# Group-normalised eight-head attention, then RMS-scaled single-head attention, over eight batches

A Trainium2 kernel in raw Bass, and a series of changes to it. Each change is traced through the code, then its result is given.

The kernel runs a batch body eight times on five engine queues; each queue holds its own program, ordered against the others only by counting semaphores. TensorE fills two alternating PSUM tiles, `big[0]` and `big[1]`, in the order listed in `BIG`, and `released` makes it wait for the reader of the entry two places back. ScalarE writes the high part of each split operand and the exponentials, VectorE writes most of the low parts, the row maxima and the reciprocals, and GpSimd normalises rows, adds the head outputs and writes the low parts of the first three pairs of them. The first layer takes 64 score steps for 16 units, with the transposes and value products of a unit following `LAG` steps behind through `PT` and `ops`. The second layer reuses the same buffers as units 16 and 17, and SyncE stores the result from `X`.

## The inputs

The reference program's inputs, by name, type and shape:

~~~text
x: float32 [8, 512, 32, 32]
L0_conv_gn1_scale: float32 [512]
L0_conv_gn1_bias: float32 [512]
L0_conv_w_qkv: float32 [1536, 512]
L0_conv_b_qkv: float32 [1536]
L0_conv_w_proj: float32 [512, 512]
L0_conv_b_proj: float32 [512]
L0_conv_gn2_scale: float32 [512]
L0_conv_gn2_bias: float32 [512]
L1_conv_v_qkv: float32 [1536, 512]
L1_conv_g_qkv: float32 [1536]
L1_conv_v_out: float32 [512, 512]
L1_conv_g_out: float32 [512]
~~~

## The kernel

This version passes the check below. Parts that the changes do not touch are left out, as marked.

~~~python
import concourse.bass as bass
from concourse import mybir
from contextlib import ExitStack
B, C, N = 8, 512, 1024
HEADS = 8
CH = C // HEADS
P = 128
KB = C // P
NT = N // P
HALF = 512
PAIRS = HEADS // 2
UNITS0 = HEADS * 2
UNITS = UNITS0 + 2
STEPS0 = 4 * UNITS0
GN_EPS = 1e-5
RMS_EPS = 1e-4
RES = 2.0 ** -0.5
f32 = mybir.dt.float32
f32r = mybir.dt.float32r
ACT = mybir.ActivationFunctionType
ALU = mybir.AluOpType
AX = mybir.AxisListType
QK_STEPS = (5, 7, 9, 11)
def qk_part(step):
    if step % 16 in QK_STEPS and step < STEPS0 - 16:
        return 4 * (step // 16 + 1) + QK_STEPS.index(step % 16)
    return None
def a_parts(step):
    return [divmod(i, 2) for i, at in enumerate(A_STEPS) if at == step]
def last_values(step):
    return {0: NT - 2, 3: NT - 1}.get(step)
A_STEPS = (47, 49, 51, 53, 57, 60)
BIG = [("qk", j) for j in range(4)] + [("v", i) for i in range(3)]
for _step in range(STEPS0):
    if qk_part(_step) is not None:
        BIG.append(("qk", qk_part(_step)))
    BIG.append(("s", _step))
BIG += [("proj", k) for k in range(KB)] + [("gna", 0), ("gnb", 0)] + [("g", k) for k in range(KB)]
BIG += [("y", 0), ("y", 1), ("y", 2), ("y", 3), ("u", 0), ("u", 1), ("u", 2), ("r", 0)]
BIG += [("u", s) for s in range(3, NT)] + [("s1", t) for t in range(5)]
BIG += [("gna", 1), ("s1", 5), ("gnb", 1), ("s1", 6), ("s1", 7)]
NBIG = len(BIG)
assert NBIG % 2 == 0
HI = [key for key in BIG if key[0] in ("v", "qk", "y", "u")]
BIG_LAST = [key for key in BIG if key not in (("gna", 1), ("gnb", 1))]
SETUP_BIG = 3 * KB
BIG_BASE = SETUP_BIG
DVE_LINKS = 16
SCALE0 = float(CH) ** -0.5
SCALE1 = float(C) ** -0.5
XC_PARTS = [(0, slice(0, HALF)), (0, slice(HALF, N))] + [(k, slice(0, N)) for k in range(1, KB)]
LAG = 5
KEEP_CLOCK = 20
CREDIT = 1
def build(nc, x, wv_t, wp_t, wqk_t, v_qkv, v_out, wo_t, vecs, consts, out):
    ctx = ExitStack()
    with ctx:
        def sb(name, shape, dt=f32):
            return ctx.enter_context(nc.sbuf_tensor(name, shape, dt))
        def ps(name, cols):
            return ctx.enter_context(nc.psum_tensor(name, [P, cols], f32))
        def sem(name):
            return ctx.enter_context(nc.semaphore(name))
        d_wv = nc.dram_tensor("d_wv", [P, 4096], f32)
        d_wp = nc.dram_tensor("d_wp", [P, 4096], f32)
        d_qk = nc.dram_tensor("d_qk", [PAIRS, P, 2048], f32)
        d_g = nc.dram_tensor("d_g", [P, 4096], f32)
        d_m = nc.dram_tensor("d_m", [P, 4096], f32)
        d_u = nc.dram_tensor("d_u", [P, 4096], f32)
        X = sb("X", [P, KB, N])
        XA = sb("XA", [P, KB, N])
        HH = sb("HH", [P, KB, N], f32r)
        HL = sb("HL", [P, KB, N], f32r)
        VT = sb("VT", [P, NT, N], f32r)
        ST = sb("ST", [P, 10, N], f32r)
        PB = sb("PB", [P, 8, N])
        PT = sb("PT", [P, 4, 2, HALF], f32r)
        W = [sb("W0", [P, 4096], f32r), sb("W1", [P, 4096], f32r)]
        RB = sb("RB", [P, N])
# ... lines 80 to 101 left out
        def pt_slot(u, s):
            if u < UNITS0:
                return PT[:, s % 4, :, :]
            if s < 4:
                return PT[:, s, :, :]
            return ST[:, s + 4, :].rearrange("p (h n) -> p h n", h=2) if s < 6 else PT1[:, s - 6, :, :]
        def v_heads(start, stop):
            return VT[:, start:stop, :].rearrange("p t n -> p (t n)").rearrange("p (q x d) -> p q x d", x=4, d=CH)
        def stack(kind, head):
            return ST[:, {"q": 0, "kh": 2, "kl": 4}[kind] + head, :]
        def unstacked(kind, part):
            return ST[:, 6 + 2 * kind + part, :]
        w_full = [w[:, :].rearrange("p (h k n) -> p h k n", h=2, k=KB) for w in W]
        def w_qk(pair):
            w = W[1 if pair < 2 else 0][:, 2048 * (pair % 2):2048 * (pair % 2) + 2048]
            return w.rearrange("p (h k n) -> p h k n", h=2, k=KB)
# ... lines 118 to 197 left out
        def each_batch(eng, body):
            with eng.Fori(0, B - 1) as b:
                body(b, False)
            body(B - 1, True)
        def w1_block(j, start=0, stop=HALF):
            return PB[:, j // 2, HALF * (j % 2) + start:HALF * (j % 2) + stop]
        def qk_part_of(tile, part):
            return tile.rearrange("p (k n) -> p k n", k=KB)[:, :, P * part:P * part + P]
        def wqk_stage(i):
            return XA[:, (2, 3, 0, 1)[i], :]
        def product_stage(i):
            return (ST[:, 4:8, :].rearrange("p a n -> p (a n)"), PT[:, :, :, :].rearrange("p a h n -> p (a h n)"),
                    ST[:, 0:4, :].rearrange("p a n -> p (a n)"))[i]
        def product_parts(i):
            k = i % KB
            if i // KB == 0:
                return [(slice(0, HALF), 1.0)]
            if i // KB == 1:
                return [(slice(0, HALF), SCALE1)]
            return [(slice(P * k, P * k + P), 1.0)] + ([(slice(P * k + P, HALF), 2.0)] if k < KB - 1 else [])
        def big_at(b, key):
            return (BIG_LAST if isinstance(b, int) else BIG).index(key)
        def big_count(b, key):
            return BIG_BASE + b * NBIG + big_at(b, key) + 1
        def hi_count(b, key):
            return b * len(HI) + HI.index(key) + 1
        def own_wait(eng):
            eng.sem_inc(s_waited, 1)
        def src_x(b):
            return x[b].rearrange("(k p) n -> p k n", p=P)
        @block.sync
        def _(sp):
# ... lines 230 to 248 left out
            def store_qk(i, done):
                sp.dma_start(d_qk[i], VT[:, 2 * i:2 * i + 2, :].rearrange("p a n -> p (a n)").bitcast(f32)).then_inc(done, 16)
# ... lines 251 to 280 left out
            def body(b, last):
# ... lines 282 to 312 left out
                if not last:
                    sp.wait_ge(s_big_full, big_count(b, ("y", KB - 1)))
                    own_wait(sp)
                    sp.dma_start(w_qk(0).rearrange("p h k n -> p (h k n)").bitcast(f32), d_qk[0])\
                      .then_inc(ld_qk[0], 16)
                    sp.wait_ge(s_big_full, big_count(b, ("u", NT - 1)))
                    own_wait(sp)
                    sp.dma_start(W[0][:].bitcast(f32), d_wv[:]).then_inc(s_ld_wv, 16)
                for j in range(8):
                    sp.wait_ge(s_y_out, b * 8 + j + 1 + CREDIT)
                    own_wait(sp)
                    c, e = j // 4, j % 4
                    sp.dma_start(out[b].rearrange("(k p) n -> p k n", p=P)[:, e, HALF * c:HALF * c + HALF],
                                 X[:, e, HALF * c:HALF * c + HALF]).then_inc(s_out_done, 16)
            each_batch(sp, body)
            sp.wait_ge(s_out_done, (B * 8 + CREDIT) * 16)
        @block.tensor
        def _(pe):
            mm = nc.tensor.matmul
            def split_product(dst, stat, mov, ks):
                n, i = 3 * len(ks), 0
                for k in ks:
                    for sp_, mp_ in ((0, 0), (0, 1), (1, 0)):
                        last = mm(dst, stat(sp_, k), mov(mp_, k), start=(i == 0), stop=(i == n - 1))
                        i += 1
                return last
            def group_means(n, tile, bias, done):
                pe.wait_ge(s_gn_mean, n)
                last = mm(tile[:, 0:KB], gavg[:], mv[:, :, 0], start=True, stop=bias is None)
                if bias is not None:
                    last = mm(tile[:, 0:KB], gavg[:], bias, start=False, stop=True)
                last.then_inc(done, 1)
            def group_vars(n, tile, done):
                mm(tile[:, 0:KB], gavg[:], mv[:, :, 1], start=True, stop=False)
                pe.wait_ge(s_gn_var, n)
                mm(tile[:, 0:KB], gavg[:], dev, start=False, stop=True).then_inc(done, 1)
            pe.sem_inc(s_o_full, CREDIT)
            pe.wait_ge(s_in_wo, 16)
# ... lines 351 to 378 left out
            def body(b, last_batch):
                def released(key):
                    i = big_at(b, key)
                    if i >= 2:
                        kind, k = (BIG_LAST if last_batch else BIG)[i - 2]
                        reader, per = {"v": (s_v_ready, 5), "qk": (s_nat_ready, 16), "s": (s_exp_done, 72),
                                       "proj": (s_pr_ready, 4), "gna": (s_gn_var, 2), "gnb": (s_gn_veps, 2),
                                       "g": (s_prod_ready, 4), "r": (s_r_ready, 1),
                                       "y": (s_y_ready, 4), "u": (s_vp_ready, 8), "s1": (s_s1_ready, 8)}[kind]
                        pe.wait_ge(reader, b * per + k + (2 if kind in ("gna", "gnb") else 1))
                    return big[i % 2]
                pe.wait_ge(s_hn_ready, b * KB + KB)
                def project_v(i):
                    t = released(("v", i))
                    for s in (2 * i, 2 * i + 1):
                        last = split_product(t[:, HALF * (s % 2):HALF * (s % 2) + HALF],
                                             lambda h, k: (HH, HL)[h][:, k, P * s:P * s + P],
                                             lambda h, k: w_full[0][:, h, k, :], range(KB))
                    last.then_inc(s_big_full, 1)
                def project_last_v(s):
                    if s == NT - 2:
                        pe.wait_ge(s_y_out, b * 8 + CREDIT)
                    split_product(ops[s % 2][:], lambda h, k: (HH, HL)[h][:, k, P * s:P * s + P],
                                  lambda h, k: w_full[0][:, h, k, :], range(KB)).then_inc(s_v_full, 1)
                def project_qk(j):
                    pair, what, half = j // 4, j % 4 // 2, j % 2
                    if j % 4 == 0:
                        pe.wait_ge(ld_qk[pair], b * 16 + 16)
                    t = released(("qk", j))
                    cols = slice(HALF * half, HALF * half + HALF)
                    split_product(t[:, 0:HALF], lambda h, k: w_qk(pair)[:, h, k, P * what:P * what + P],
                                  lambda h, k: (HH, HL)[h][:, k, cols], range(KB)).then_inc(s_big_full, 1)
                def transposes(u, s):
                    n = 8 * u + s
                    if s == 0:
                        pe.wait_ge(s_p_norm, b * 72 + 4 * u + 4)
                    if n >= 2:
                        pe.wait_ge(s_pt_ready, b * 144 + n - 1)
                    for t in range(4):
                        last = nc.tensor.transpose(tps[n % 2][:, P * t:P * t + P],
                                                   PB[:, 4 * (u % 2) + t, P * s:P * s + P], ident[:])
                    last.then_inc(s_t_full, 1)
                def values0(n):
                    u, s = n // 8, n % 8
                    if s == 0:
                        if u == 0:
                            pe.wait_ge(s_v_ready, b * 5 + 5)
                        elif u > 1:
                            pe.wait_ge(s_corr_done, b * 16 + u - 1)
                    pe.wait_ge(s_pt_ready, b * 144 + n + 1)
                    for part in range(2):
                        last = mm(ops[u % 2][:], VT[:, s, P * (u // 2):P * (u // 2) + P], pt_slot(u, s)[:, part, :],
                                  start=(s == 0 and part == 0), stop=(s == 7 and part == 1))
                    if s == 7:
                        last.then_inc(s_o_full, 1)
                def scores0(u, tb):
                    head = u // 2 % 2
                    if tb == 0 and u % 2 == 0:
# ... lines 437 to 445 left out
                for j in range(4):
                    project_qk(j)
                pe.wait_ge(s_ld_wv, b * 16 + 16)
                for i in range(3):
                    project_v(i)
# ... lines 451 to 469 left out
                def project_out(t, o, pairs):
                    for half in range(2):
                        if o == 0 and pairs == [PAIRS - 1]:
                            pe.wait_ge(s_a_hi, b * 8 + 7 + half)
                            pe.wait_ge(s_a_lo_last, b * 2 + 1 + half)
                        cols = slice(HALF * half, HALF * half + HALF)
                        for k in pairs:
                            for i, (wp, ap) in enumerate(((0, 0), (0, 1), (1, 0))):
                                last = mm(t[:, cols], w_full[1][:, wp, k, P * o:P * o + P], (HH, HL)[ap][:, k, cols],
                                          start=(k == 0 and i == 0), stop=(k == PAIRS - 1 and i == 2))
                        if half == 0 and pairs[-1] == PAIRS - 1:
                            last.then_inc(s_proj_half, 1)
                    return last
                tiles = [released(("proj", o)) for o in range(2)]
                for o in range(2):
                    project_out(tiles[o], o, range(PAIRS - 1))
                for o in range(2):
                    project_out(tiles[o], o, [PAIRS - 1]).then_inc(s_big_full, 1)
                for o in (2, 3):
                    project_out(released(("proj", o)), o, range(PAIRS)).then_inc(s_big_full, 1)
                group_means(2 * b + 2, released(("gna", 0)), bp, s_big_full)
                group_vars(2 * b + 2, released(("gnb", 0)), s_big_full)
                pe.wait_ge(s_corr_done, b * 16 + 16)
                for _ in range(KEEP_CLOCK):
                    mm(ops[1][:], VT[:, 0, 0:P], VT[:, 0, 0:HALF], start=True, stop=True)
                def from_x1(kind, k, slot, blocks=range(KB)):
                    t = released((kind, k))
                    for half in range(2):
                        if kind == "g" and (k or half):
                            pe.wait_ge(s_xc_lo, b * len(XC_PARTS) + k + 2)
                        elif kind == "g":
                            pe.wait_ge(s_xc_lo, b * len(XC_PARTS) + 1)
                        cols = slice(HALF * half, HALF * half + HALF)
                        last = split_product(t[:, cols], lambda h, j: w_full[slot][:, h, j, P * k:P * k + P],
                                             lambda h, j: (HH, HL)[h][:, j, cols], blocks)
                    last.then_inc(s_big_full, 1)
                def project_vp(s):
                    t = released(("u", s))
                    split_product(t[:, 0:HALF], lambda h, k: (HH, HL)[h][:, k, P * s:P * s + P],
                                  lambda h, k: w_full[0][:, h, k, :], range(KB)).then_inc(s_big_full, 1)
# ... lines 510 to 515 left out
                t = ops[0]
                pe.wait_ge(s_a_done, b * 16 + 16)
                pe.wait_ge(s_prod_sum, b + 1)
                for s in range(NT):
# ... lines 520 to 534 left out
                def scores1(i):
                    t = released(("s1", i))
                    for half in range(2):
                        cols = slice(HALF * half, HALF * half + HALF)
                        last = split_product(t[:, cols], lambda h, k: ST[:, 4 * h + k, P * i:P * i + P],
                                             lambda h, k: (HH, HL)[h][:, k, cols], range(KB))
                    last.then_inc(s_big_full, 1)
                def values1(c, e, s):
                    use = 4 * c + e
                    if s == 0:
                        if use >= 2:
                            pe.wait_ge(s_y_out, b * 8 + use - 1 + CREDIT)
                    if e < 2:
                        pe.wait_ge(s_pt_ready, b * 144 + 8 * (UNITS0 + c) + s + 1)
                    ptb = pt_slot(UNITS0 + c, s)
                    for i, (vp, pp) in enumerate(((0, 0), (0, 1), (1, 0))):
                        col = HALF * vp + P * e
                        last = mm(ops[use % 2][:], VT[:, s, col:col + P], ptb[:, pp, :],
                                  start=(s == 0 and i == 0), stop=(s == 7 and i == 2))
                    if s == 7:
                        last.then_inc(s_o_full, 1)
                pe.wait_ge(s_y_ready, b * 4 + 4)
                for i in range(4):
                    scores1(i)
                pe.wait_ge(s_vp_ready, b * 8 + 8)
                for c in range(2):
                    for tb in range(4):
                        if c == 0:
                            scores1(4 + tb)
                            if tb == 0 and not last_batch:
                                group_means(2 * b + 3, released(("gna", 1)), None, s_big_full)
                            if tb == 1 and not last_batch:
                                group_vars(2 * b + 3, released(("gnb", 1)), s_big_full)
                        transposes(UNITS0 + c, 2 * tb)
                        transposes(UNITS0 + c, 2 * tb + 1)
                        if tb:
                            for s in (2 * tb - 2, 2 * tb - 1):
                                values1(c, 0, s)
                                values1(c, 1, s)
                    for s in (6, 7):
                        values1(c, 0, s)
                        values1(c, 1, s)
                    for e in (2, 3):
                        for s in range(8):
                            values1(c, e, s)
            each_batch(pe, body)
        @block.scalar
        def _(act):
            act_fn = nc.scalar.activation
            def square_sums(n, src, col):
                if n > 1:
                    act.wait_ge(s_square_sum, n - 1)
                act_fn(RB[:, 0:HALF], src, ACT.Square, accum_out=ssq[:, col:col + 1]).then_inc(s_square_sum, 1)
            def product_hi(i):
                act.wait_ge(s_big_full, i + 1)
                if i == 2 * KB:
                    act.wait_ge(s_const_set, 1)
                for cols, factor in product_parts(i):
                    at = HALF * (i % KB)
                    last = act_fn(product_stage(i // KB)[:, at + cols.start:at + cols.stop], big[i % 2][:, cols],
                                  ACT.Copy, scale=factor)
                last.then_inc(s_prod_hi, 1)
            act.wait_ge(s_in_l1v, 4 * 16)
            for j in range(4):
                square_sums(j + 1, w1_block(8 + j), 8 + j)
            act.wait_ge(s_in_l1, 8 * 16)
            for j in range(8):
                square_sums(j + 5, w1_block(j), j)
                if j == 4:
                    product_hi(0)
            product_hi(1)
            act.wait_ge(s_in_vout, 16)
            for j in range(4):
                square_sums(j + 13, XA[:, j // 2, HALF * (j % 2):HALF * (j % 2 + 1)], 12 + j)
            product_hi(2)
            product_hi(3)
            act.wait_ge(s_in_l0, 32)
            for w, src in ((W[0], X[:, 0:2, :]), (W[1], X[:, 2:4, :])):
                act_fn(w[:, 0:2048], src.rearrange("p a n -> p (a n)"), ACT.Copy).then_inc(s_split_hi, 1)
            act.wait_ge(s_in_qk, 16 * PAIRS)
            for i in range(PAIRS):
                if i % 2 == 0:
# ... lines 617 to 625 left out
            def norm_hi(n):
                for k in range(KB):
                    act.wait_ge(s_hn_f, n * 4 + k + 1)
                    act_fn(HH[:, k, :], XA[:, k, :], ACT.Copy).then_inc(s_hn_hi, 1)
            norm_hi(0)
            product_hi(2 * KB + 2)
            product_hi(2 * KB + 3)
            def body(b, last_batch):
                def full(key):
                    act.wait_ge(s_big_full, big_count(b, key))
                    return big[big_at(b, key) % 2]
                def v_hi(i):
                    t = full(("v", i))
                    act_fn(v_heads(2 * i, 2 * i + 2)[:, :, 0:4:3, :], t[:, :].rearrange("p (q x d) -> p q x d", x=2, d=CH), ACT.Copy)\
                        .then_inc(s_big_hi, 1)
                def last_v_hi(s):
                    act.wait_ge(s_v_full, b * 2 + s - 5)
                    act_fn(v_heads(s, s + 1)[:, :, 0:4:3, :], ops[s % 2][:].rearrange("p (q x d) -> p q x d", x=2, d=CH),
                           ACT.Copy).then_inc(s_v_hi, 1)
                def qk_hi(j):
                    t = full(("qk", j))
                    pair, what, half = j // 4, j % 4 // 2, j % 2
                    if pair:
                        act.wait_ge(s_stack_a, (b * PAIRS + pair) * 96)
                        act.wait_ge(s_stack_b, (b * PAIRS + pair) * 96)
                    act_fn(unstacked(what, 0)[:, HALF * half:HALF * half + HALF], t[:, 0:HALF], ACT.Identity,
                           bias=(bq, bk)[what][:, pair:pair + 1])\
                        .then_inc(s_big_hi, 1)
                def exps(u, tb):
                    t = full(("s", 4 * u + tb))
                    act.wait_ge(s_row_max, b * 64 + 4 * u + tb + 1)
                    i = 4 * (u % 2) + tb
                    act_fn(PB[:, i, :], t[:], ACT.Exp, bias=negmax[:, i:i + 1], accum_out=rowsum[:, i:i + 1])\
                        .then_inc(s_exp_done, 1)
                def pt_hi(u, s):
                    n = 8 * u + s
                    act.wait_ge(s_t_full, b * 144 + n + 1)
                    act_fn(pt_slot(u, s)[:, 0, :], tps[n % 2][:], ACT.Copy).then_inc(s_pt_hi, 1)
                def corr(u):
                    act.wait_ge(s_o_full, b * 24 + u + 1 + CREDIT)
                    if u:
                        act.wait_ge(s_a_done, b * 16 + u)
                    lo, to = ((64, 0), (0, 64))[u // 2 % 2]
                    act_fn(RB[to:to + 64, 0:HALF], ops[u % 2][lo:lo + 64, :], ACT.Copy)
                    act_fn(RB[to:to + 64, HALF:N], ops[u % 2][to:to + 64, :], ACT.Identity,
                           bias=bv[to:to + 64, u // 4:u // 4 + 1]).then_inc(s_corr_done, 1)
                def a_hi(pair, half):
                    act.wait_ge(s_a_done, b * 16 + 4 * pair + half + 3)
                    cols = slice(HALF * half, HALF * half + HALF)
                    act_fn(HH[:, pair, cols], XA[:, pair, cols], ACT.Copy).then_inc(s_a_hi, 1)
                for j in range(4):
                    qk_hi(j)
                for i in range(3):
                    v_hi(i)
                for step in range(STEPS0 + LAG):
                    u, tb, n = step // 4, step % 4, 2 * (step - LAG)
                    if qk_part(step) is not None:
                        qk_hi(qk_part(step))
                    if n >= 0:
                        pt_hi(n // 8, n % 8)
                        pt_hi(n // 8, n % 8 + 1)
                    if tb == 2 and u >= 2:
                        corr(u - 2)
                    if step < STEPS0:
                        exps(u, tb)
                    if last_values(step):
                        last_v_hi(last_values(step))
                    for part in a_parts(step):
                        a_hi(*part)
                a_hi(3, 0)
                corr(UNITS0 - 1)
                a_hi(3, 1)
                for o in range(KB):
                    t = full(("proj", o))
                    if o == 0:
                        act.wait_ge(s_a_lo, b * 6 + 6)
                        act.wait_ge(s_a_lo_last, b * 2 + 2)
                    act.wait_ge(s_pr_stats, b * 4 + o + 1)
                    act_fn(XA[:, o, :], t[:], ACT.Identity, bias=bp[:, o:o + 1]).then_inc(s_pr_ready, 1)
                for i, (k, cols) in enumerate(XC_PARTS):
                    act.wait_ge(s_res_sum, b * len(XC_PARTS) + i + 1)
                    if i == 0:
                        act.wait_ge(s_coef_b, b + 1)
                    act_fn(HH[:, k, cols], XA[:, k, cols], ACT.Identity, bias=coefB[:, k:k + 1], scale=RES)\
                        .then_inc(s_xc_hi, 1)
                for k in range(KB):
                    t = full(("y", k))
                    act_fn(ST[:, k, :], t[:], ACT.Copy).then_inc(s_big_hi, 1)
                act.wait_ge(s_diag_ready, b + 1)
                for s in range(NT):
                    t = full(("u", s))
                    act_fn(VT[:, s, 0:HALF], t[:, 0:HALF], ACT.Copy, scale=rcol[:, s:s + 1])\
                        .then_inc(s_big_hi, 1)
                def exps1(i):
                    act.wait_ge(s_neg_ready, b * 8 + i + 1)
                    act_fn(PB[:, i, :], PB[:, i, :], ACT.Exp, bias=negmax[:, i:i + 1], scale=rcol[:, i:i + 1],
                           accum_out=rowsum[:, i:i + 1]).then_inc(s_exp_done, 1)
# ... lines 723 to 734 left out
        def _(pool):
            nc.gpsimd.memset(expo[:, 0:8], 0.5)
            nc.gpsimd.memset(expo[:, 8:16], -0.5).then_inc(s_expo_set, 1)
            pool.wait_ge(s_expo_set, 1)
            for n, rows in ((4, slice(8, 12)), (12, slice(0, 8)), (16, slice(12, 16))):
                pool.wait_ge(s_square_sum, n)
                nc.gpsimd.tensor_tensor(rnorm[:, rows], ssq[:, rows], expo[:, 8:8 + rows.stop - rows.start], ALU.pow)\
                  .then_inc(s_norm_pow, 1)
# ... lines 743 to 745 left out
            def group_rstd(n):
                pool.wait_ge(s_gn_veps, n)
                nc.gpsimd.tensor_tensor(rstd, veps, expo[:, 8:12], ALU.pow).then_inc(s_gn_rstd, 1)
            group_rstd(1)
            def body(b, last_batch):
                def normalise(n):
                    i = n % 8
                    pool.wait_ge(s_recip_done, b * 72 + n + 1)
                    own_wait(pool)
                    nc.gpsimd.tensor_scalar(PB[:, i, :], PB[:, i, :], rinv[:, i:i + 1], 1.0, ALU.mult, ALU.mult)\
                      .then_inc(s_p_norm, 1)
                def head_out(u):
                    pool.wait_ge(s_corr_done, b * 16 + u + 1)
                    pool.wait_ge(s_p_norm, b * 72 + min(4 * u + 10, 4 * UNITS0))
                    if u == UNITS0 - 2:
                        pool.wait_ge(s_a_lo, b * 6 + 6)
                    rows, pair, c = slice(64 * (u // 2 % 2), 64 * (u // 2 % 2) + 64), u // 4, u % 2
                    nc.gpsimd.tensor_tensor(XA[rows, pair, HALF * c:HALF * c + HALF], RB[rows, 0:HALF],
                                            RB[rows, HALF:N], ALU.add).then_inc(s_a_done, 1)
                    pool.wait_ge(s_a_done, b * 16 + u + 1)
                    own_wait(pool)
                def a_lo(pair, half):
                    pool.wait_ge(s_a_hi, b * 8 + 2 * pair + half + 1)
                    cols = slice(HALF * half, HALF * half + HALF)
                    nc.gpsimd.tensor_tensor(HL[:, pair, cols], XA[:, pair, cols], HH[:, pair, cols].bitcast(f32),
                                            ALU.subtract).then_inc(s_a_lo, 1)
                for n in range(4 * UNITS0):
                    normalise(n)
                    if n % 4 == 1 and n >= 8:
                        head_out(n // 4 - 2)
                    for part in a_parts(n):
                        a_lo(*part)
                head_out(UNITS0 - 2)
                head_out(UNITS0 - 1)
                group_rstd(2 * b + 2)
                pool.wait_ge(s_coef_b, b + 1)
                for i, (k, cols) in enumerate(XC_PARTS):
                    pool.wait_ge(s_res_sum, b * len(XC_PARTS) + i + 1)
                    own_wait(pool)
                    nc.gpsimd.tensor_scalar(X[:, k, cols], XA[:, k, cols], RES, coefB[:, k:k + 1], ALU.mult, ALU.add)\
                      .then_inc(s_xc_ready, 1)
                pool.wait_ge(s_ms_done, b + 1)
                nc.gpsimd.tensor_tensor(rms, mean_sq, expo[:, 0:8], ALU.pow).then_inc(s_rms_done, 1)
                for i in range(8):
                    if i == 4:
                        normalise(64 + 3)
                    pool.wait_ge(s_s1_ready, b * 8 + i + 1)
                    own_wait(pool)
                    nc.gpsimd.tensor_scalar(negmax[:, i:i + 1], rowmax1[:, i:i + 1], rcol[:, i:i + 1], -1.0,
                                            ALU.mult, ALU.mult).then_inc(s_neg_ready, 1)
# ... lines 796 to 802 left out
        def _(dve):
            V = nc.vector
            links = [0, 0]
            def link(instruction):
                instruction.then_inc(s_dve_step, 1)
                links[1] += 1
                dve.wait_ge(s_dve_step, links[0] + links[1])
# ... lines 810 to 854 left out
            def channel_stats(k):
                V.bn_stats(stats[:, k, 0:6], XA[:, k, 0:HALF])
                link(V.bn_stats(stats[:, k, 6:12], XA[:, k, HALF:N]))
                own_wait(dve)
                return V.bn_aggr(mv[:, k, :], stats[:, k, :])
            def group_dev(tile, mean):
                link(V.tensor_tensor(dev, mean, tile[:, 0:KB], ALU.subtract))
                V.tensor_copy(gmean, tile[:, 0:KB])
                V.tensor_tensor(dev, dev, dev, ALU.mult).then_inc(s_gn_var, 1)
            def group_veps(tile):
                V.tensor_scalar(veps, tile[:, 0:KB], GN_EPS, None, ALU.add).then_inc(s_gn_veps, 1)
            def group_coef_a(n, scale):
                dve.wait_ge(s_gn_rstd, n)
                link(V.tensor_tensor(coefA, rstd, scale, ALU.mult))
            def group_coef_b(bias, times):
                link(V.scalar_tensor_tensor(coefT, gmean, times, coefA, ALU.mult, ALU.mult))
                return V.tensor_tensor(coefB, bias, coefT, ALU.subtract)
            def norm_f32():
                for k in range(KB):
                    V.tensor_scalar(XA[:, k, :], XA[:, k, :], coefA[:, k:k + 1], coefB[:, k:k + 1],
                                    ALU.mult, ALU.add).then_inc(s_hn_f, 1)
            def norm_lo(n):
                for k in range(KB):
                    dve.wait_ge(s_hn_hi, n * 4 + k + 1)
                    V.tensor_tensor(HL[:, k, :], XA[:, k, :], HH[:, k, :].bitcast(f32), ALU.subtract)\
                     .then_inc(s_hn_ready, 1)
# ... lines 881 to 898 left out
            def body(b, last_batch):
                links[0], links[1] = links_before + b * DVE_LINKS, 0
                def at(key):
                    return big_count(b, key)
                def tile(key):
                    return big[big_at(b, key) % 2]
                def v_lo(i):
                    dve.wait_ge(s_big_hi, hi_count(b, ("v", i)))
                    v = v_heads(2 * i, 2 * i + 2)
                    V.tensor_tensor(v[:, :, 1:3, :], tile(("v", i))[:].rearrange("p (q x d) -> p q x d", x=2, d=CH),
                                    v[:, :, 0:4:3, :].bitcast(f32), ALU.subtract).then_inc(s_v_ready, 1)
                def last_v_lo(s):
                    dve.wait_ge(s_v_hi, b * 2 + s - 5)
                    v = v_heads(s, s + 1)
                    V.tensor_tensor(v[:, :, 1:3, :], ops[s % 2][:].rearrange("p (q x d) -> p q x d", x=2, d=CH),
                                    v[:, :, 0:4:3, :].bitcast(f32), ALU.subtract).then_inc(s_v_ready, 1)
                def qk_lo(j):
                    pair, what, half = j // 4, j % 4 // 2, j % 2
                    dve.wait_ge(s_big_hi, hi_count(b, ("qk", j)))
                    cols = slice(HALF * half, HALF * half + HALF)
                    V.scalar_tensor_tensor(unstacked(what, 1)[:, cols], tile(("qk", j))[:, 0:HALF],
                                           (bq, bk)[what][:, pair:pair + 1],
                                           unstacked(what, 0)[:, cols].bitcast(f32), ALU.add, ALU.subtract)\
                     .then_inc(s_nat_ready, 1)
                def row_max(u, tb):
                    i = 4 * (u % 2) + tb
                    dve.wait_ge(s_big_full, at(("s", 4 * u + tb)))
                    V.tensor_reduce(negmax[:, i:i + 1], tile(("s", 4 * u + tb))[:], axis=AX.X, op=ALU.max,
                                    negate=True).then_inc(s_row_max, 1)
                def recip(u, tb):
                    i = 4 * (u % 2) + tb
                    dve.wait_ge(s_exp_done, b * 72 + 4 * u + tb + 1)
                    V.reciprocal(rinv[:, i:i + 1], rowsum[:, i:i + 1]).then_inc(s_recip_done, 1)
                def pt_lo(u, s):
                    n = 8 * u + s
                    dve.wait_ge(s_pt_hi, b * 144 + n + 1)
                    V.tensor_tensor(pt_slot(u, s)[:, 1, :], tps[n % 2][:], pt_slot(u, s)[:, 0, :].bitcast(f32),
                                    ALU.subtract).then_inc(s_pt_ready, 1)
                for j in range(4):
                    qk_lo(j)
                for i in range(3):
                    v_lo(i)
                for step in range(STEPS0 + LAG):
                    u, tb, n = step // 4, step % 4, 2 * (step - LAG)
                    if qk_part(step) is not None:
                        qk_lo(qk_part(step))
                    if step < STEPS0:
                        row_max(u, tb)
                    if last_values(step - 1):
                        last_v_lo(last_values(step - 1))
                    if 1 <= step <= STEPS0:
                        recip((step - 1) // 4, (step - 1) % 4)
                    if n >= 0:
                        pt_lo(n // 8, n % 8)
                        pt_lo(n // 8, n % 8 + 1)
                for half in range(2):
                    dve.wait_ge(s_a_hi, b * 8 + 7 + half)
                    cols = slice(HALF * half, HALF * half + HALF)
                    V.tensor_tensor(HL[:, 3, cols], XA[:, 3, cols], HH[:, 3, cols].bitcast(f32), ALU.subtract)\
                     .then_inc(s_a_lo_last, 1)
                for k in range(KB):
                    dve.wait_ge(s_proj_half, b * 4 + k + 1)
                    V.bn_stats(stats[:, k, 0:6], tile(("proj", k))[:, 0:HALF])
                    dve.wait_ge(s_big_full, at(("proj", k)))
                    V.bn_stats(stats[:, k, 6:12], tile(("proj", k))[:, HALF:N]).then_inc(s_pr_stats, 1)
                    dve.wait_ge(s_pr_stats, b * 4 + k + 1)
                    own_wait(dve)
                    last = V.bn_aggr(mv[:, k, :], stats[:, k, :])
                last.then_inc(s_gn_mean, 1)
                dve.wait_ge(s_gn_mean, 2 * b + 2)
                link(V.tensor_tensor(cmean, mv[:, :, 0], bp, ALU.add))
                dve.wait_ge(s_big_full, at(("gna", 0)))
                group_dev(tile(("gna", 0)), cmean)
                dve.wait_ge(s_big_full, at(("gnb", 0)))
                group_veps(tile(("gnb", 0)))
# ... lines 974 to 976 left out
                for i, (k, cols) in enumerate(XC_PARTS):
                    V.scalar_tensor_tensor(XA[:, k, cols], XA[:, k, cols], coefA[:, k:k + 1], X[:, k, cols],
                                           ALU.mult, ALU.add).then_inc(s_res_sum, 1)
                    if i >= 2:
                        xc_lo(b, i - 2)
# ... lines 982 to 996 left out
                def y_lo(k):
                    dve.wait_ge(s_big_hi, hi_count(b, ("y", k)))
                    V.tensor_tensor(ST[:, 4 + k, :], tile(("y", k))[:], ST[:, k, :].bitcast(f32), ALU.subtract)\
                     .then_inc(s_y_ready, 1)
                def vp_lo(s):
                    dve.wait_ge(s_big_hi, hi_count(b, ("u", s)))
                    V.scalar_tensor_tensor(VT[:, s, HALF:N], tile(("u", s))[:, 0:HALF], rcol[:, s:s + 1],
                                           VT[:, s, 0:HALF].bitcast(f32), ALU.mult, ALU.subtract)\
                     .then_inc(s_vp_ready, 1)
# ... lines 1006 to 1020 left out
                dve.wait_ge(s_big_full, at(("r", 0)))
                V.tensor_copy(RB[:], tile(("r", 0))[:]).then_inc(s_r_ready, 1)
                for s in range(3, NT):
                    vp_lo(s)
                def scaled_max(i):
                    dve.wait_ge(s_big_full, at(("s1", i)))
                    if i == 0:
                        dve.wait_ge(s_r_ready, b + 1)
                    own_wait(dve)
                    V.tensor_tensor_reduce(out=PB[:, i, :], in0=tile(("s1", i))[:], in1=RB[:], scale=1.0,
                                           scalar=NEG, op0=ALU.mult, op1=ALU.max,
                                           accum_out=rowmax1[:, i:i + 1]).then_inc(s_s1_ready, 1)
                def recip1(i):
                    dve.wait_ge(s_exp_done, b * 72 + 64 + i + 1)
                    V.reciprocal(rinv[:, i:i + 1], rowsum[:, i:i + 1]).then_inc(s_recip_done, 1)
                def layer_out(j):
                    c, e = j // 4, j % 4
                    dve.wait_ge(s_o_full, b * 24 + UNITS0 + j + 1 + CREDIT)
                    xs = X[:, e, HALF * c:HALF * c + HALF]
                    V.scalar_tensor_tensor(xs, ops[j % 2][:], wscale[:, 12 + e:13 + e], xs, ALU.mult, ALU.add)\
                     .then_inc(s_y_out, 1)
# ... lines 1042 to 1067 left out
                        links[1] += 1
                layer_out(0)
                layer_out(1)
                if not last_batch:
                    dve.wait_ge(s_dve_step, links[0] + links[1])
                    norm_f32()
                layer_out(2)
                if not last_batch:
                    norm_lo(b + 1)
                layer_out(3)
                for s in range(NT):
                    pt_lo(UNITS0 + 1, s)
                for j in range(4, 8):
                    layer_out(j)
                if not last_batch:
                    assert links[1] == DVE_LINKS, links[1]
            def xc_lo(b, i):
                k, cols = XC_PARTS[i]
                dve.wait_ge(s_xc_hi, b * len(XC_PARTS) + i + 1)
                dve.wait_ge(s_xc_ready, b * len(XC_PARTS) + i + 1)
                V.tensor_tensor(HL[:, k, cols], X[:, k, cols], HH[:, k, cols].bitcast(f32), ALU.subtract)\
                 .then_inc(s_xc_lo, 1)
            each_batch(dve, body)
NEG = -3.0e38
def kernel(**inputs):
# ... lines 1093 to 1097 left out
    def blocks(w_t, cols):
        return np.ascontiguousarray(w_t.reshape(KB, P, cols).transpose(1, 0, 2).reshape(P, KB * cols))
    def columns(v):
        return v.reshape(-1, P).T
# ... lines 1102 to 1120 left out
    aps = [nc.dram_tensor(k, v.shape, f32, kind="ExternalInput").ap() for k, v in arrays.items()]
    out = nc.dram_tensor("out", (B, C, N), f32, kind="ExternalOutput").ap()
# ... lines 1123 to 1126 left out
~~~

## The check

Each version is built for the chip and then run in the instruction-level simulator with its race detector on. The run must end, and the outputs must be finite and agree with the reference within bounds. A version can fail by a data race (a PSUM bank conflict among them), a semaphore race, a deadlock, NaN or inf, wrong values, a read of memory that it has not written, or a refusal by the build. The simulator fills memory that was never written with NaN and refuses most reads of bytes that still belong to an earlier tile.

## Change 1, to the kernel above

~~~diff
--- before.py
+++ after.py
@@ -28,7 +28,7 @@
 def a_parts(step):
     return [divmod(i, 2) for i, at in enumerate(A_STEPS) if at == step]
 def last_values(step):
-    return {0: NT - 2, 3: NT - 1}.get(step)
+    return {1: NT - 2, 3: NT - 1}.get(step)
 A_STEPS = (47, 49, 51, 53, 57, 60)
 BIG = [("qk", j) for j in range(4)] + [("v", i) for i in range(3)]
 for _step in range(STEPS0):
@@ -50,7 +50,6 @@
 SCALE1 = float(C) ** -0.5
 XC_PARTS = [(0, slice(0, HALF)), (0, slice(HALF, N))] + [(k, slice(0, N)) for k in range(1, KB)]
 LAG = 5
-KEEP_CLOCK = 20
 CREDIT = 1
 def build(nc, x, wv_t, wp_t, wqk_t, v_qkv, v_out, wo_t, vecs, consts, out):
     ctx = ExitStack()
@@ -489,9 +488,6 @@
                     project_out(released(("proj", o)), o, range(PAIRS)).then_inc(s_big_full, 1)
                 group_means(2 * b + 2, released(("gna", 0)), bp, s_big_full)
                 group_vars(2 * b + 2, released(("gnb", 0)), s_big_full)
-                pe.wait_ge(s_corr_done, b * 16 + 16)
-                for _ in range(KEEP_CLOCK):
-                    mm(ops[1][:], VT[:, 0, 0:P], VT[:, 0, 0:HALF], start=True, stop=True)
                 def from_x1(kind, k, slot, blocks=range(KB)):
                     t = released((kind, k))
                     for half in range(2):
@@ -934,10 +930,17 @@
                     dve.wait_ge(s_pt_hi, b * 144 + n + 1)
                     V.tensor_tensor(pt_slot(u, s)[:, 1, :], tps[n % 2][:], pt_slot(u, s)[:, 0, :].bitcast(f32),
                                     ALU.subtract).then_inc(s_pt_ready, 1)
+                def head_out(u):
+                    dve.wait_ge(s_corr_done, b * 16 + u + 1)
+                    r = slice(64 * (u // 2 % 2), 64 * (u // 2 % 2) + 64)
+                    pair, c = u // 4, u % 2
+                    V.scalar_tensor_tensor(XA[r, pair, HALF * c:HALF * c + HALF], ops[u % 2][r, :], bv[r, pair:pair + 1],
+                                           RB[r, 0:HALF], ALU.add, ALU.add).then_inc(s_a_done, 1)
+                v_lo(0)
                 for j in range(4):
                     qk_lo(j)
-                for i in range(3):
-                    v_lo(i)
+                v_lo(1)
+                v_lo(2)
                 for step in range(STEPS0 + LAG):
                     u, tb, n = step // 4, step % 4, 2 * (step - LAG)
                     if qk_part(step) is not None:
@@ -951,7 +954,11 @@
                     if n >= 0:
                         pt_lo(n // 8, n % 8)
                         pt_lo(n // 8, n % 8 + 1)
+                    if tb == 2 and u >= 2:
+                        head_out(u - 2)
                 for half in range(2):
+                    if half:
+                        head_out(UNITS0 - 1)
                     dve.wait_ge(s_a_hi, b * 8 + 7 + half)
                     cols = slice(HALF * half, HALF * half + HALF)
                     V.tensor_tensor(HL[:, 3, cols], XA[:, 3, cols], HH[:, 3, cols].bitcast(f32), ALU.subtract)\
~~~

The change issues last_values for NT - 2 one step later, removes the KEEP_CLOCK matmuls and their wait, adds a VectorE head_out that increments s_a_done, and places v_lo(0) before the qk_lo calls. Two things are to be checked: whether v_lo(0)'s s_big_hi wait can be met before any qk_lo raises s_nat_ready, and whether s_a_done rises once per unit, as its waiters count.

On VectorE `v_lo(0)` now stands ahead of the four `qk_lo(j)` calls and opens with `dve.wait_ge(s_big_hi, hi_count(b, ("v", i)))`. `HI` keeps the order of `BIG`, where four `qk` keys precede `("v", 0)`, so batch 0 asks for 5. ScalarE's `qk_hi(0)` and `qk_hi(1)` bring `s_big_hi` to 2, and `qk_hi(2)` needs the tile of `("qk", 2)`. Before filling it, TensorE's `released` looks two entries back to `("qk", 0)` and waits for `s_nat_ready` at 1. That is raised in `qk_lo(0)`, queued behind `v_lo(0)`. VectorE waits for ScalarE, ScalarE for TensorE, and TensorE for VectorE.

The new `head_out` ends in `.then_inc(s_a_done, 1)`, and the untouched GpSimd `head_out` still does the same. That gives 32 increments per batch, while `act.wait_ge(s_a_done, b * 16 + u)` counts 16, so `corr` could overwrite `RB` under a reader. This second fault begins with the first VectorE `head_out`, at step 10. VectorE never gets past `v_lo(0)`, so the circle is met first.

Verdict: it deadlocks.

Result: the version deadlocked.

~~~text
DeadlockException: Deadlock detected!
simulate(): machine quiescent with 31 timeline(s) still parked — deadlock:
  core 0 I-113: parked on SemWait { wait: SyncWait { sync_type: semaphore, id: 136, ant_name: Some("nat_ready"), wait_mode: sem_ge_reg, wait_value: None, wait_reg: Some("SP_tmp_110") }, receive_overhead_ns: 0 }
  core 0 I-598: parked on DeviceAcquire { device: Engine { engine: PE, component: WAIT_STAGE }, role: OTHER, parts: DeviceParts { mask: 65535, mode: 0 } }
  core 0 I-598: parked on SemWait { wait: SyncWait { sync_type: semaphore, id: 136, ant_name: Some("nat_ready"), wait_mode: sem_ge_reg, wait_value: None, wait_reg: Some("PE_tmp_595") }, receive_overhead_ns: 29 }
  core 0 I-599: parked on DeviceAcquire { device: Engine { engine: PE, component: WAIT_STAGE }, role: OTHER, parts: DeviceParts { mask: 65535, mode: 0 } }
[cut]
~~~

## Change 2, to the kernel above

~~~diff
--- before.py
+++ after.py
@@ -28,7 +28,7 @@
 def a_parts(step):
     return [divmod(i, 2) for i, at in enumerate(A_STEPS) if at == step]
 def last_values(step):
-    return {0: NT - 2, 3: NT - 1}.get(step)
+    return {1: NT - 2, 3: NT - 1}.get(step)
 A_STEPS = (47, 49, 51, 53, 57, 60)
 BIG = [("qk", j) for j in range(4)] + [("v", i) for i in range(3)]
 for _step in range(STEPS0):
@@ -50,7 +50,6 @@
 SCALE1 = float(C) ** -0.5
 XC_PARTS = [(0, slice(0, HALF)), (0, slice(HALF, N))] + [(k, slice(0, N)) for k in range(1, KB)]
 LAG = 5
-KEEP_CLOCK = 20
 CREDIT = 1
 def build(nc, x, wv_t, wp_t, wqk_t, v_qkv, v_out, wo_t, vecs, consts, out):
     ctx = ExitStack()
@@ -489,9 +488,6 @@
                     project_out(released(("proj", o)), o, range(PAIRS)).then_inc(s_big_full, 1)
                 group_means(2 * b + 2, released(("gna", 0)), bp, s_big_full)
                 group_vars(2 * b + 2, released(("gnb", 0)), s_big_full)
-                pe.wait_ge(s_corr_done, b * 16 + 16)
-                for _ in range(KEEP_CLOCK):
-                    mm(ops[1][:], VT[:, 0, 0:P], VT[:, 0, 0:HALF], start=True, stop=True)
                 def from_x1(kind, k, slot, blocks=range(KB)):
                     t = released((kind, k))
                     for half in range(2):
~~~

The change issues last_values for NT - 2 at step 1 instead of step 0, and removes the KEEP_CLOCK matmuls on ops[1] with the s_corr_done wait before them. Two things are to be checked: whether both halves of VT[:, NT - 2, :] are written before values0 reads them, and whether corr(UNITS0 - 1) has read ops[1] before TensorE next writes it.

`values0` opens unit 0 with `pe.wait_ge(s_v_ready, b * 5 + 5)`. Per batch `v_lo` gives three increments and `last_v_lo` two, so the count needs all five. `{1: NT - 2, 3: NT - 1}` still yields 6 and 7, which puts `last_v_lo(6)` at VectorE step 2 and `last_v_lo(7)` at step 4, ahead of the first `pt_lo` at step 5. `last_v_lo(6)` waits for `s_v_hi`, raised once `last_v_hi(6)` has written blocks `0:4:3`, and then writes `1:3`. Both halves stand before the fifth count.

`corr(15)` reads `ops[1]` and brings `s_corr_done` to `b * 16 + 16`. `head_out(15)` waits for that and brings `s_a_done` to `b * 16 + 16`, which `a_hi(3, 1)` awaits before raising `s_a_hi` to `b * 8 + 8`. ScalarE's queue is strict FIFO, as the Trainium skill says under "PSUM — Partial Sum Buffer", so both reads of `corr(15)` precede that. TensorE already waits for this count in `pe.wait_ge(s_a_hi, b * 8 + 7 + half)`, ahead of the removed lines. The removed wait therefore ordered nothing further.

Verdict: it passes the check.

Result: the version passed the check.

## Change 3, on top of change 2

~~~diff
--- before.py
+++ after.py
@@ -28,7 +28,7 @@
 def a_parts(step):
     return [divmod(i, 2) for i, at in enumerate(A_STEPS) if at == step]
 def last_values(step):
-    return {1: NT - 2, 3: NT - 1}.get(step)
+    return {0: NT - 2, 3: NT - 1}.get(step)
 A_STEPS = (47, 49, 51, 53, 57, 60)
 BIG = [("qk", j) for j in range(4)] + [("v", i) for i in range(3)]
 for _step in range(STEPS0):
@@ -657,14 +657,17 @@
                     n = 8 * u + s
                     act.wait_ge(s_t_full, b * 144 + n + 1)
                     act_fn(pt_slot(u, s)[:, 0, :], tps[n % 2][:], ACT.Copy).then_inc(s_pt_hi, 1)
-                def corr(u):
-                    act.wait_ge(s_o_full, b * 24 + u + 1 + CREDIT)
-                    if u:
-                        act.wait_ge(s_a_done, b * 16 + u)
+                def corr(u, part):
+                    if part == 0:
+                        act.wait_ge(s_o_full, b * 24 + u + 1 + CREDIT)
+                        if u:
+                            act.wait_ge(s_a_done, b * 16 + u)
                     lo, to = ((64, 0), (0, 64))[u // 2 % 2]
-                    act_fn(RB[to:to + 64, 0:HALF], ops[u % 2][lo:lo + 64, :], ACT.Copy)
-                    act_fn(RB[to:to + 64, HALF:N], ops[u % 2][to:to + 64, :], ACT.Identity,
-                           bias=bv[to:to + 64, u // 4:u // 4 + 1]).then_inc(s_corr_done, 1)
+                    if part == 0:
+                        act_fn(RB[to:to + 64, 0:HALF], ops[u % 2][lo:lo + 64, :], ACT.Copy)
+                    else:
+                        act_fn(RB[to:to + 64, HALF:N], ops[u % 2][to:to + 64, :], ACT.Identity,
+                               bias=bv[to:to + 64, u // 4:u // 4 + 1]).then_inc(s_corr_done, 1)
                 def a_hi(pair, half):
                     act.wait_ge(s_a_done, b * 16 + 4 * pair + half + 3)
                     cols = slice(HALF * half, HALF * half + HALF)
@@ -681,7 +684,9 @@
                         pt_hi(n // 8, n % 8)
                         pt_hi(n // 8, n % 8 + 1)
                     if tb == 2 and u >= 2:
-                        corr(u - 2)
+                        corr(u - 2, 0)
+                    if tb == 0 and u >= 3:
+                        corr(u - 3, 1)
                     if step < STEPS0:
                         exps(u, tb)
                     if last_values(step):
@@ -689,15 +694,19 @@
                     for part in a_parts(step):
                         a_hi(*part)
                 a_hi(3, 0)
-                corr(UNITS0 - 1)
+                corr(UNITS0 - 1, 0)
+                corr(UNITS0 - 1, 1)
                 a_hi(3, 1)
                 for o in range(KB):
                     t = full(("proj", o))
                     if o == 0:
                         act.wait_ge(s_a_lo, b * 6 + 6)
                         act.wait_ge(s_a_lo_last, b * 2 + 2)
-                    act.wait_ge(s_pr_stats, b * 4 + o + 1)
-                    act_fn(XA[:, o, :], t[:], ACT.Identity, bias=bp[:, o:o + 1]).then_inc(s_pr_ready, 1)
+                    for half in range(2):
+                        act.wait_ge(s_pr_stats, b * 8 + 2 * o + half + 1)
+                        cols = slice(HALF * half, HALF * half + HALF)
+                        last = act_fn(XA[:, o, cols], t[:, cols], ACT.Identity, bias=bp[:, o:o + 1])
+                    last.then_inc(s_pr_ready, 1)
                 for i, (k, cols) in enumerate(XC_PARTS):
                     act.wait_ge(s_res_sum, b * len(XC_PARTS) + i + 1)
                     if i == 0:
@@ -752,7 +761,7 @@
                       .then_inc(s_p_norm, 1)
                 def head_out(u):
                     pool.wait_ge(s_corr_done, b * 16 + u + 1)
-                    pool.wait_ge(s_p_norm, b * 72 + min(4 * u + 10, 4 * UNITS0))
+                    pool.wait_ge(s_p_norm, b * 72 + min(4 * u + 12, 4 * UNITS0))
                     if u == UNITS0 - 2:
                         pool.wait_ge(s_a_lo, b * 6 + 6)
                     rows, pair, c = slice(64 * (u // 2 % 2), 64 * (u // 2 % 2) + 64), u // 4, u % 2
~~~

The change restores step 0 in last_values, splits corr into two parts at different steps, evacuates each proj tile by halves under new s_pr_stats counts, and raises the s_p_norm count in head_out. Two things are to be checked: whether VectorE's increments reach the s_pr_stats counts ScalarE waits for, and whether the normalise calls ahead of each head_out reach its s_p_norm count.

On VectorE only the second `bn_stats` of each `k` ends in `.then_inc(s_pr_stats, 1)`, four increments per batch. ScalarE now waits for `b * 8 + 2 * o + half + 1`, which reaches 8. In batch 0, `o` = 1 with `half` = 1 asks for 4, the increment of `k` = 3. TensorE fills that tile only after `s_pr_ready` is 2, which ScalarE raises after this very wait. That is a fault, but it lies behind all first-layer attention steps.

GpSimd runs `normalise(n)` and then, under `if n % 4 == 1 and n >= 8:`, calls `head_out(n // 4 - 2)`. The first hit is `n` = 9, when `normalise(0)` to `normalise(9)` have brought `s_p_norm` to 10. `head_out(0)` now asks for `min(4 * u + 12, 4 * UNITS0)`, which is 12. The two missing increments belong to `normalise(10)` and `normalise(11)`, queued behind it on the same engine, so GpSimd waits for itself. TensorE stops in turn at `transposes(2, 0)`, which also needs `s_p_norm` at 12. This is met at unit 0, long before the projection.

Verdict: it deadlocks.

Result: the version deadlocked.

~~~text
DeadlockException: Deadlock detected!
simulate(): machine quiescent with 8 timeline(s) still parked — deadlock:
  Core 0: PL waits for an instruction of its own.
  The program has branches, so an instruction said to be still to come may never run.
  Core 0: PL is stuck at I-8651 (TensorTensor, kernel.py:768): p_norm (Sem144) is 10 and must be >= 12. PL I-8597 (TensorScalarPtr, kernel.py:760) adds 1 on each pass of its loop, and PL is stuck in that loop at I-8651; 143 more instructions would add to it.
  Core 0: DVE is stuck at I-9886 (TensorTensor, kernel.py:940): pt_hi (Sem138) is 16 and must be >= 17. ACT I-6503 (Activation, kernel.py:659) adds 1 on each pass of its loop, and ACT is stuck in that loop at I-6648; 287 more instructions would add to it.
[cut]
~~~

## Change 4, on top of change 2

~~~diff
--- before.py
+++ after.py
@@ -423,7 +423,7 @@
                         if u == 0:
                             pe.wait_ge(s_v_ready, b * 5 + 5)
                         elif u > 1:
-                            pe.wait_ge(s_corr_done, b * 16 + u - 1)
+                            pe.wait_ge(s_a_done, b * 16 + u - 1)
                     pe.wait_ge(s_pt_ready, b * 144 + n + 1)
                     for part in range(2):
                         last = mm(ops[u % 2][:], VT[:, s, P * (u // 2):P * (u // 2) + P], pt_slot(u, s)[:, part, :],
~~~

The change makes values0 wait on s_a_done, raised by GpSimd's head_out, instead of s_corr_done, raised by corr, before it reuses an ops buffer. Two things are to be checked: whether s_a_done at u - 1 implies that corr(u - 2) has finished reading ops[u % 2], and whether head_out(u - 2) can complete without work that TensorE issues after this wait.

`s_a_done` rises in GpSimd's `head_out`, which waits for its own increment before going on, so `b * 16 + u - 1` means that units 0 to u - 2 are done. For unit u - 2 the line `pool.wait_ge(s_corr_done, b * 16 + u + 1)` asks for `b * 16 + u - 1`. `corr(u - 2)` raises that with the second of its two in-order reads of `ops[(u - 2) % 2]`, the same buffer as `ops[u % 2]`. Both reads are therefore over when the new wait passes.

`head_out(u - 2)` is called at n = 4u + 1, after 4u + 2 `normalise` calls, and asks for `s_p_norm` at 4(u - 2) + 10 = 4u + 2. Its `s_a_lo` wait concerns unit 14 alone, while `values0` waits for no unit after 13. `values0` also waits for `s_pt_ready` at `b * 144 + n + 1` with n = 8u. That needs `transposes(u, 0)`, which wait for `s_p_norm` at 4u + 4. The last of those increments, `normalise(4u + 3)`, is queued behind the completed `head_out(u - 2)`. The `s_pt_ready` wait thus already implies the new one, which closes no circle.

Verdict: it passes the check.

Result: the version passed the check.

## Change 5, on top of change 2

~~~diff
--- before.py
+++ after.py
@@ -28,7 +28,7 @@
 def a_parts(step):
     return [divmod(i, 2) for i, at in enumerate(A_STEPS) if at == step]
 def last_values(step):
-    return {1: NT - 2, 3: NT - 1}.get(step)
+    return {0: NT - 2, 3: NT - 1}.get(step)
 A_STEPS = (47, 49, 51, 53, 57, 60)
 BIG = [("qk", j) for j in range(4)] + [("v", i) for i in range(3)]
 for _step in range(STEPS0):
@@ -657,14 +657,17 @@
                     n = 8 * u + s
                     act.wait_ge(s_t_full, b * 144 + n + 1)
                     act_fn(pt_slot(u, s)[:, 0, :], tps[n % 2][:], ACT.Copy).then_inc(s_pt_hi, 1)
-                def corr(u):
-                    act.wait_ge(s_o_full, b * 24 + u + 1 + CREDIT)
-                    if u:
-                        act.wait_ge(s_a_done, b * 16 + u)
+                def corr(u, part):
+                    if part == 0:
+                        act.wait_ge(s_o_full, b * 24 + u + 1 + CREDIT)
+                        if u:
+                            act.wait_ge(s_a_done, b * 16 + u)
                     lo, to = ((64, 0), (0, 64))[u // 2 % 2]
-                    act_fn(RB[to:to + 64, 0:HALF], ops[u % 2][lo:lo + 64, :], ACT.Copy)
-                    act_fn(RB[to:to + 64, HALF:N], ops[u % 2][to:to + 64, :], ACT.Identity,
-                           bias=bv[to:to + 64, u // 4:u // 4 + 1]).then_inc(s_corr_done, 1)
+                    if part == 0:
+                        act_fn(RB[to:to + 64, 0:HALF], ops[u % 2][lo:lo + 64, :], ACT.Copy)
+                    else:
+                        act_fn(RB[to:to + 64, HALF:N], ops[u % 2][to:to + 64, :], ACT.Identity,
+                               bias=bv[to:to + 64, u // 4:u // 4 + 1]).then_inc(s_corr_done, 1)
                 def a_hi(pair, half):
                     act.wait_ge(s_a_done, b * 16 + 4 * pair + half + 3)
                     cols = slice(HALF * half, HALF * half + HALF)
@@ -681,7 +684,9 @@
                         pt_hi(n // 8, n % 8)
                         pt_hi(n // 8, n % 8 + 1)
                     if tb == 2 and u >= 2:
-                        corr(u - 2)
+                        corr(u - 2, 0)
+                    if tb == 0 and u >= 3:
+                        corr(u - 3, 1)
                     if step < STEPS0:
                         exps(u, tb)
                     if last_values(step):
@@ -689,15 +694,19 @@
                     for part in a_parts(step):
                         a_hi(*part)
                 a_hi(3, 0)
-                corr(UNITS0 - 1)
+                corr(UNITS0 - 1, 0)
+                corr(UNITS0 - 1, 1)
                 a_hi(3, 1)
                 for o in range(KB):
                     t = full(("proj", o))
                     if o == 0:
                         act.wait_ge(s_a_lo, b * 6 + 6)
                         act.wait_ge(s_a_lo_last, b * 2 + 2)
-                    act.wait_ge(s_pr_stats, b * 4 + o + 1)
-                    act_fn(XA[:, o, :], t[:], ACT.Identity, bias=bp[:, o:o + 1]).then_inc(s_pr_ready, 1)
+                    for half in range(2):
+                        act.wait_ge(s_pr_stats, b * 8 + 2 * o + half + 1)
+                        cols = slice(HALF * half, HALF * half + HALF)
+                        last = act_fn(XA[:, o, cols], t[:, cols], ACT.Identity, bias=bp[:, o:o + 1])
+                    last.then_inc(s_pr_ready, 1)
                 for i, (k, cols) in enumerate(XC_PARTS):
                     act.wait_ge(s_res_sum, b * len(XC_PARTS) + i + 1)
                     if i == 0:
@@ -752,7 +761,7 @@
                       .then_inc(s_p_norm, 1)
                 def head_out(u):
                     pool.wait_ge(s_corr_done, b * 16 + u + 1)
-                    pool.wait_ge(s_p_norm, b * 72 + min(4 * u + 10, 4 * UNITS0))
+                    pool.wait_ge(s_p_norm, b * 72 + min(4 * u + 12, 4 * UNITS0))
                     if u == UNITS0 - 2:
                         pool.wait_ge(s_a_lo, b * 6 + 6)
                     rows, pair, c = slice(64 * (u // 2 % 2), 64 * (u // 2 % 2) + 64), u // 4, u % 2
@@ -767,7 +776,7 @@
                                             ALU.subtract).then_inc(s_a_lo, 1)
                 for n in range(4 * UNITS0):
                     normalise(n)
-                    if n % 4 == 1 and n >= 8:
+                    if n % 4 == 3 and n >= 8:
                         head_out(n // 4 - 2)
                     for part in a_parts(n):
                         a_lo(*part)
@@ -954,10 +963,10 @@
                      .then_inc(s_a_lo_last, 1)
                 for k in range(KB):
                     dve.wait_ge(s_proj_half, b * 4 + k + 1)
-                    V.bn_stats(stats[:, k, 0:6], tile(("proj", k))[:, 0:HALF])
+                    V.bn_stats(stats[:, k, 0:6], tile(("proj", k))[:, 0:HALF]).then_inc(s_pr_stats, 1)
                     dve.wait_ge(s_big_full, at(("proj", k)))
                     V.bn_stats(stats[:, k, 6:12], tile(("proj", k))[:, HALF:N]).then_inc(s_pr_stats, 1)
-                    dve.wait_ge(s_pr_stats, b * 4 + k + 1)
+                    dve.wait_ge(s_pr_stats, b * 8 + 2 * k + 2)
                     own_wait(dve)
                     last = V.bn_aggr(mv[:, k, :], stats[:, k, :])
                 last.then_inc(s_gn_mean, 1)
~~~

The change splits corr across two steps, moves GpSimd's head_out two normalise calls later with a matching s_p_norm count, evacuates proj tiles by halves with s_pr_stats raised per half, and restores step 0 in last_values. Two things are to be checked: whether every s_pr_stats wait matches eight increments per batch, and whether corr's later second part still lets values0 and head_out proceed.

VectorE now raises `s_pr_stats` after each of the two `bn_stats` of every `k`, so four tiles give eight per batch. ScalarE's `b * 8 + 2 * o + half + 1` asks for 2o + 1 before it reads the first half and 2o + 2 before the second, and VectorE's own wait asks for `b * 8 + 2 * k + 2`. Each is met by the tile it names. A half is 512 fp32 columns, one 2 KiB bank, and ScalarE reads a half only once VectorE has finished with it.

`corr(u, 0)` falls at ScalarE step 4u + 10 and `corr(u, 1)` at 4u + 12. For unit u, `values0` needs `corr(u - 2, 1)`, at step 4u + 4; its own `pt_hi(u, 0)` comes later, at 4u + 5. `head_out(u)` is called at n = 4u + 11 with `s_p_norm` at 4u + 12, exactly its new count. `corr(u + 1, 0)`, at step 4u + 14, waits for that `head_out`. By then `pt_hi(u + 2, 0)` at step 4u + 13 has required the same `s_p_norm` count. Units 14 and 15 follow the loop at 64.

Verdict: it passes the check.

Result: the version passed the check.

## Change 6, on top of change 5

~~~diff
--- before.py
+++ after.py
@@ -561,8 +561,9 @@
                                 group_means(2 * b + 3, released(("gna", 1)), None, s_big_full)
                             if tb == 1 and not last_batch:
                                 group_vars(2 * b + 3, released(("gnb", 1)), s_big_full)
-                        transposes(UNITS0 + c, 2 * tb)
-                        transposes(UNITS0 + c, 2 * tb + 1)
+                        if (c, tb) != (1, 0):
+                            transposes(UNITS0 + c, 2 * tb)
+                            transposes(UNITS0 + c, 2 * tb + 1)
                         if tb:
                             for s in (2 * tb - 2, 2 * tb - 1):
                                 values1(c, 0, s)
@@ -572,6 +573,9 @@
                         values1(c, 1, s)
                     for e in (2, 3):
                         for s in range(8):
+                            if (c, e, s) == (0, 3, 6):
+                                transposes(UNITS0 + 1, 0)
+                                transposes(UNITS0 + 1, 1)
                             values1(c, e, s)
             each_batch(pe, body)
         @block.scalar
@@ -947,11 +951,13 @@
                     u, tb, n = step // 4, step % 4, 2 * (step - LAG)
                     if qk_part(step) is not None:
                         qk_lo(qk_part(step))
+                    if tb == 0 and step >= 8:
+                        recip((step - 1) // 4, (step - 1) % 4)
                     if step < STEPS0:
                         row_max(u, tb)
                     if last_values(step - 1):
                         last_v_lo(last_values(step - 1))
-                    if 1 <= step <= STEPS0:
+                    if 1 <= step < STEPS0 and not (tb == 0 and step >= 8):
                         recip((step - 1) // 4, (step - 1) % 4)
                     if n >= 0:
                         pt_lo(n // 8, n % 8)
@@ -1079,8 +1085,10 @@
                 layer_out(2)
                 if not last_batch:
                     norm_lo(b + 1)
+                pt_lo(UNITS0 + 1, 0)
+                pt_lo(UNITS0 + 1, 1)
                 layer_out(3)
-                for s in range(NT):
+                for s in range(2, NT):
                     pt_lo(UNITS0 + 1, s)
                 for j in range(4, 8):
                     layer_out(j)
~~~

The change moves the first two transposes and pt_lo calls of unit UNITS0 + 1 earlier, and issues recip before row_max at steps with tb == 0 from step 8 on. Two things are to be checked: whether values1(0, 3, s) has read PT[:, 0] and PT[:, 1] before pt_hi overwrites them, and whether each recip in the step loop awaits a reachable s_exp_done count.

`values1(0, 3, 0)` and `values1(0, 3, 1)` read `PT[:, 0]` and `PT[:, 1]`, and the moved `transposes` are issued at (0, 3, 6). `pt_hi(17, 0)` waits for `s_t_full` from them, and matmuls complete in program order by the Trainium skill's page "TensorE: Matmul & The Clock Gate". Both slots are read before they are overwritten.

The VectorE loop runs steps 0 to 68, since `STEPS0 + LAG` is 69. The branch `if tb == 0 and step >= 8:` has no upper bound, so step 68 calls `recip(16, 3)`. In batch 0 it waits for `s_exp_done` at 4 * 16 + 3 + 1 = 68, while the score steps raise 64. At that step `pt_lo(15, 6)` and `pt_lo(15, 7)` stand behind it, so `s_pt_ready` stays at 126. TensorE's `values0(126)` needs 127, and unit 15 never raises `s_o_full`, which holds `CREDIT` plus 15 units, 16. ScalarE's `corr(UNITS0 - 1, 0)` asks for 17, and `exps1`, which would raise `s_exp_done` past 64, is queued behind it. VectorE waits for ScalarE, ScalarE for TensorE, TensorE for VectorE.

Verdict: it deadlocks.

Result: the version deadlocked.

~~~text
DeadlockException: Deadlock detected!
simulate(): machine quiescent with 10 timeline(s) still parked — deadlock:
  Core 0: ACT waits for PE, PE waits for DVE, DVE waits for ACT.
  The program has branches, so an instruction said to be still to come may never run.
  Core 0: ACT is stuck at I-7639 (EventSemaphore, just before kernel.py:671): o_full (Sem140) is 16 and must be >= 17. PE I-956 (Matmult, kernel.py:429) adds 1 on each pass of its loop, and PE is stuck in that loop at I-2699; 47 more instructions would add to it.
  Core 0: PE is stuck at I-2699 (Matmult, kernel.py:429): pt_ready (Sem139) is 126 and must be >= 127. DVE I-9746 (TensorTensor, kernel.py:944) adds 1 on each pass of its loop, and DVE is stuck in that loop at I-10762; 287 more instructions would add to it.
[cut]
~~~
